# A change to a kernel

A Trainium2 kernel in raw Bass. Each change is traced through the code before it is run; then its result is given, and at the end why.

## The inputs

From the reference program:

~~~python
kernel_name = 'mk_recurrent_d1_jaxref_r8_b316b1'
~~~

The reference program's inputs, by name, type and shape:

~~~text
L0_attn_u: float32 [4, 256, 256]
L0_attn_W_in: float32 [1156, 256]
L0_attn_W_conv: float32 [640, 1, 4]
L0_attn_b_conv: float32 [640]
L0_attn_dt_bias: float32 [4]
L0_attn_A_log: float32 [4]
L0_attn_D: float32 [4]
L0_attn_norm_w: float32 [512]
L0_attn_W_out: float32 [256, 512]
L0_ffn_wg: float32 [256, 8]
L0_ffn_fc1_w: float32 [8, 256, 1024]
L0_ffn_fc1_b: float32 [8, 1024]
L0_ffn_fc2_w: float32 [8, 1024, 256]
L0_ffn_fc2_b: float32 [8, 256]
~~~

## The kernel

This version passes the check below. Parts that the changes do not touch are left out, as marked.

~~~python
from contextlib import ExitStack
import concourse.bass as bass
from concourse import mybir
F32 = mybir.dt.float32
BF16 = mybir.dt.bfloat16
I32 = mybir.dt.int32
U32 = mybir.dt.uint32
ALU = mybir.AluOpType
ACT = mybir.ActivationFunctionType
AX_X = mybir.AxisListType.X
P = 128
TAPS = 4
EPS = 1e-5
DROPPED = float(1 << 20)
def layer(nc, x, w_in_t, w_small, head_params, channel_params, w_out_t,
          fc1_w, fc1_b, fc2_w, fc2_b, out):
    TOKENS, DM = x.shape
    KD = DM // P
    TILES = TOKENS // P
    HEADS = head_params.shape[1] // 3
    DI = w_out_t.shape[0]
    HT = DI // P
    STATE = (w_in_t.shape[1] - 2 * DI - HEADS) // 2
    EXPERTS, _, HIDDEN = fc1_w.shape
    FT = HIDDEN // P
    CHOICES = 2
    CAP = CHOICES * TOKENS // EXPERTS
    SLOTS = EXPERTS * CAP
    CH = CAP // P
    REC = DM + 2
    SPAN = 512
    SPANS = TOKENS // SPAN
    TPS = SPAN // P
    SEQ = 256
    NSMALL = HEADS + EXPERTS
    CTILES = HT + 1
    assert HT == HEADS and STATE == 64 and CH == 2 and KD == 2
    slots_dram = nc.dram_tensor("expert_slots", [SLOTS, REC], F32).ap()
    moe_dram = nc.dram_tensor("moe_rows", [TOKENS, DM], F32).ap()
    with ExitStack() as ctx:
        def sb(name, shape, dt=F32):
            return ctx.enter_context(nc.sbuf_tensor(name, shape, dt))
        def sem(name):
            return ctx.enter_context(nc.semaphore(name))
        bank = [ctx.enter_context(nc.psum_tensor(f"bank{i}", [P, 512], F32)) for i in range(8)]
        x_sb = sb("x_sb", [P, TILES, DM])
        rec = sb("rec", [P, CHOICES, TILES, REC])
        xn_t = sb("xn_t", [P, KD, TOKENS])
        win = sb("win", [P, KD, w_in_t.shape[1]])
        wsmall = sb("wsmall", [P, KD, NSMALL])
        heads = sb("heads", [P, 3 * HEADS])
# ... lines 52 to 58 left out
        ident = sb("ident", [P, P])
        later = sb("later", [P, P])
        upto = sb("upto", [P, P])
        ones = sb("ones", [P, STATE])
        before16 = sb("before16", [P, P], BF16)
        ones16 = sb("ones16", [P, P], BF16)
        zeros = sb("zeros", [P, 4 * REC])
# ... lines 66 to 68 left out
        mv = sb("mv", [P, TILES, 2])
        std = sb("std", [P, TILES])
        rstd = sb("rstd", [P, TILES])
        shift = sb("shift", [P, TILES])
# ... lines 73 to 101 left out
        w1 = sb("w1", [P, 2, KD, HIDDEN])
        w2 = sb("w2", [P, 2, FT, DM])
        b1 = sb("b1", [P, 2, FT])
        b2 = sb("b2", [P, 2, DM])
        slots = sb("slots", [P, 2, CH, REC])
        slots_t = sb("slots_t", [P, 2, KD, CAP])
        hid = sb("hid", [P, FT, CAP])
        eo = sb("eo", [P, 2, CH, DM])
        gate = sb("gate", [P, 2, CH])
        row_t = sb("row_t", [P, CH])
        row_i = sb("row_i", [P, 2, CH], I32)
        moe = w1[:, :, :, :].rearrange("p u k f -> p u (k f)").rearrange("p u (t c) -> p u t c", c=DM)
        x_loaded = [sem(f"x_loaded{i}") for i in range(2)]
        small_loaded = sem("small_loaded")
        win_loaded = [sem(f"win_loaded{i}") for i in range(2)]
        wout_loaded = sem("wout_loaded")
        zeros_ready = sem("zeros_ready")
        dram_cleared = sem("dram_cleared")
        masks_ready = sem("masks_ready")
        pool_steps = sem("pool_steps")
# ... lines 122 to 125 left out
        std_ready = sem("std_ready")
        xn_ready = [sem(f"xn_ready{i}") for i in range(2)]
        shift_ready = sem("shift_ready")
        rec_copied = sem("rec_copied")
        xn_t_psum = sem("xn_t_psum")
        xn_t_ready = sem("xn_t_ready")
        small_psum = sem("small_psum")
        exp_in_ready = sem("exp_in_ready")
# ... lines 134 to 158 left out
        cb_ready = sem("cb_ready")
# ... lines 160 to 175 left out
        w_loaded = [[sem(f"w{j}_loaded{u}") for u in range(2)] for j in (1, 2)]
# ... lines 177 to 181 left out
        hid_ready = sem("hid_ready")
        fc2_psum = sem("fc2_psum")
# ... lines 184 to 198 left out
        w1_v = fc1_w.rearrange("e (k p) f -> e p k f", p=P)
        w2_v = fc2_w.rearrange("e (f p) d -> e p f d", p=P)
        HALF = TILES // 2
        STEPS = EXPERTS
# ... lines 203 to 205 left out
        def d_skip(h):
            return heads[:, 2 * HEADS + h:2 * HEADS + h + 1]
        def tap(c, j):
            return chan[:, c * TAPS + j:c * TAPS + j + 1]
        def conv_bias(c):
            return chan[:, CTILES * TAPS + c:CTILES * TAPS + c + 1]
        def norm_w(h):
            return chan[:, CTILES * TAPS + CTILES + h:CTILES * TAPS + CTILES + h + 1]
        Z = [("z", m, n) for n in range(SPANS) for m in range(HT)]
        X = [("xbc", m, n) for n in range(SPANS) for m in [HT] + list(range(HT))]
        PROJ = Z[0:5] + X[0:8] + Z[5:7] + X[8:10]+Z[7:]
        PROJ_BANKS = [0, 1, 4, 5, 6, 7]
        NPB = len(PROJ_BANKS)
        WARM_UP = 14
        DECAY_AT = 6
        PLACES_AT = 5
        XBC = [(i, m, n) for i, (kind, m, n) in enumerate(PROJ) if kind == "xbc"]
        TRANSPOSED, FC1_BANKS, FC2_BANKS, SEG, CB_THEN_Y, OUT_THEN_STATE = 0, [1, 2], [3, 4], 5, 6, 7
        NB1 = len(FC1_BANKS)
        def col0(kind, m):
            return m * P if kind == "z" else DI + m * P
        def convolved(c, n):
            return next(j for j, (_, m, nn) in enumerate(XBC) if (m, nn) == (c, n)) + 1
        block = ctx.enter_context(nc.Block())
        @block.sync
        def _(sp):
            for i in range(2):
                half = slice(i * HALF, (i + 1) * HALF)
                sp.dma_start(x_sb[:, half, :], x_v[:, half, :]).then_inc(x_loaded[i], 16)
            for n in range(2):
                c = slice(n * DI, DI if n == 0 else w_in_t.shape[1])
                sp.dma_start(win[:, :, c], win_v[:, :, c]).then_inc(win_loaded[n], 16)
            sp.wait_ge(zeros_ready, 1)
            for i in range(SLOTS // (4 * P)):
                dst = slots_dram[i * 4 * P:(i + 1) * 4 * P, :].rearrange("(p r) c -> p (r c)", p=P)
                sp.dma_start(dst, zeros[:, :]).then_inc(dram_cleared, 16)
            for i in range(TOKENS // (4 * P)):
                dst = moe_dram[i * 4 * P:(i + 1) * 4 * P, :].rearrange("(p r) c -> p (r c)", p=P)
                sp.dma_start(dst, zeros[:, 0:4 * DM]).then_inc(dram_cleared, 16)
            sp.dma_start(wout[:, :, :], w_out_t.rearrange("(h p) d -> p h d", p=P)).then_inc(wout_loaded, 16)
            def load_weights(e, u):
                sp.dma_start(w1[:, u, :, :], w1_v[e:e + 1].rearrange("e p k f -> (e p) k f")
                             ).then_inc(w_loaded[0][u], 16)
                sp.dma_start(w2[:, u, :, :], w2_v[e:e + 1].rearrange("e p f d -> (e p) f d")
                             ).then_inc(w_loaded[1][u], 16)
                sp.dma_start(b1[:, u, :], fc1_b[e:e + 1].rearrange("e p f -> (e p) f")
                             ).then_inc(bias_loaded[u], 16)
                sp.dma_start(b2[:, u, :], fc2_b[e:e + 1].to_broadcast([P, DM])
                             ).then_inc(bias_loaded[u], 16)
            def load_slots(e, u):
                sp.dma_start(slots[:, u, :, :], slots_v[e:e + 1].rearrange("e p h r -> (e p) h r")
                             ).then_inc(slots_loaded[u], 16)
            load_weights(0, 0)
            load_weights(1, 1)
            for s in scattered:
                sp.wait_ge(s, 16 * CHOICES * TILES // 4)
            load_slots(0, 0)
            load_slots(1, 1)
            for e in range(STEPS - 2):
                sp.wait_ge(slots_t_psum, e + 1)
                sp.wait_ge(slot_info, e + 1)
                load_slots(e + 2, e % 2)
                sp.wait_ge(fc2_psum, (e + 1) * CH)
                sp.wait_ge(fc2_read, CH + (e + 1) * CH)
                load_weights(e + 2, e % 2)
            for u in range(2):
# ... lines 272 to 282 left out
        def _(pool):
            done = [0]
            def step(ins):
                done[0] += 1
                return ins.then_inc(pool_steps, 1)
            nc.gpsimd.memset(zeros[:, :], 0.0).then_inc(zeros_ready, 1)
            step(nc.gpsimd.memset(ident[:, :], 0.0))
            step(nc.gpsimd.memset(later[:, :], 1.0))
            step(nc.gpsimd.memset(upto[:, :], 1.0))
            step(nc.gpsimd.memset(before16[:, :], 1.0))
            pool.wait_ge(pool_steps, 4)
            nc.gpsimd.affine_select(out=ident[:, :], in_=ident[:, :], compare_op=ALU.not_equal, fill=1.0,
                                    base=0, pattern=[[-1, P]], channel_multiplier=1).then_inc(masks_ready, 1)
            nc.gpsimd.affine_select(out=before16[:, :], in_=before16[:, :], compare_op=ALU.is_gt, fill=0.0,
                                    base=0, pattern=[[1, P]], channel_multiplier=-1).then_inc(masks_ready, 1)
            nc.gpsimd.memset(ones16[:, :], 1.0).then_inc(masks_ready, 1)
            nc.gpsimd.iota(prefer[:, :], pattern=[[-1, EXPERTS]], base=EXPERTS, channel_multiplier=0,
                           allow_small_or_imprecise_dtypes=True).then_inc(masks_ready, 1)
            nc.gpsimd.iota(slot0[:, :, :], pattern=[[0, CHOICES * TILES], [CAP, EXPERTS]], base=0,
                           channel_multiplier=0, allow_small_or_imprecise_dtypes=True).then_inc(masks_ready, 1)
            nc.gpsimd.affine_select(out=later[:, :], in_=later[:, :], compare_op=ALU.is_gt, fill=0.0,
                                    base=0, pattern=[[-1, P]], channel_multiplier=1).then_inc(masks_ready, 1)
            nc.gpsimd.affine_select(out=upto[:, :], in_=upto[:, :], compare_op=ALU.is_ge, fill=0.0,
                                    base=0, pattern=[[1, P]], channel_multiplier=-1).then_inc(masks_ready, 1)
            nc.gpsimd.memset(ones[:, :], 1.0).then_inc(masks_ready, 1)
            for k in range(CHOICES):
                nc.gpsimd.iota(rec[:, k, :, DM + 1], pattern=[[P, TILES]], base=1,
                               channel_multiplier=1, allow_small_or_imprecise_dtypes=True
                               ).then_inc(rec_copied, 1)
            for t in range(TILES):
                pool.wait_ge(xn_ready[t % 2], t // 2 + 1)
                nc.gpsimd.tensor_copy(rec[:, 1, t, 0:DM], rec[:, 0, t, 0:DM]).then_inc(rec_copied, 1)
            pool.wait_ge(rec_copied, CHOICES + TILES)
            pool.wait_ge(gates_ready, CHOICES)
            pool.wait_ge(slots_known, 1)
            pool.wait_ge(dram_cleared, 16 * (SLOTS + TOKENS) // (4 * P))
            for q in range(CHOICES * TILES):
                k, t = divmod(q, TILES)
                nc.gpsimd.indirect_dma_start(
                    out=slots_dram, out_offset=bass.IndirectOffsetOnAxis(ap=slot_i[:, q:q + 1].bitcast(U32), axis=0),
                    in_=rec[:, k, t, :], in_offset=None, bounds_check=SLOTS - 1, oob_is_err=False,
                ).then_inc(scattered[q % 4], 16)
            def stage(n):
                now = slice(n * P, (n + 1) * P)
                if n % TPS == 0:
                    pool.wait_ge(conv_read, (n // TPS + 1) * CTILES)
                if n >= 1:
                    pool.wait_ge(last_in_psum, n)
                nc.gpsimd.tensor_copy(x_chunk[:, :, :], xc[:, :, now]).then_inc(chunk_staged, 1)
                nc.gpsimd.tensor_copy(bc_chunk[:, :], bc[:, now]).then_inc(chunk_staged, 1)
                nc.gpsimd.tensor_tensor(
                    a_upto[:, :, :], a_dt[:, n, :].unsqueeze(2).to_broadcast([P, HEADS, P]),
                    upto[:, :].unsqueeze(1).to_broadcast([P, HEADS, P]), ALU.mult).then_inc(a_upto_ready, 1)
# ... lines 336 to 357 left out
        def _(act):
# ... lines 359 to 361 left out
            def act_transposed(t):
                act.wait_ge(xn_t_psum, t + 1)
                nc.scalar.copy(xn_t[:, :, t * P:(t + 1) * P],
                               bank[t % 2][:, 0:KD * P].rearrange("p (k c) -> p k c", k=KD)).then_inc(xn_t_ready, 1)
            for i in range(2):
                half = slice(i * HALF, (i + 1) * HALF)
                act.wait_ge(var_ready, i + 1)
                nc.scalar.activation(std[:, half], stat[:, 9, half], ACT.Sqrt).then_inc(std_ready, 1)
                act.wait_ge(shift_ready, i + 1)
                for t in range(i * HALF + 1, (i + 1) * HALF, 2):
                    nc.scalar.activation(rec[:, 0, t, 0:DM], x_sb[:, t, :], ACT.Identity, bias=shift[:, t:t + 1],
                                         scale=rstd[:, t:t + 1]).then_inc(xn_ready[1], 1)
                for t in range(i * HALF, (i + 1) * HALF):
                    act_transposed(t)
            act.wait_ge(small_loaded, 48)
            nc.scalar.activation(a_exp[:, :], a_log, ACT.Exp).then_inc(exp_out_ready, 1)
            act.wait_ge(exp_in_ready, 1)
            nc.scalar.activation(ex[:, :, :], lg[:, :, :], ACT.Exp).then_inc(exp_out_ready, 1)
            act.wait_ge(exp_in_ready, 2)
            nc.scalar.activation(dtw[:, 2, :, :], dtw[:, 1, :, :], ACT.Exp).then_inc(exp_out_ready, 1)
            def conv_silu(j):
                _, m, n = XBC[j]
                act.wait_ge(conv_ready, j + 1)
                dst = bc[:, n * SPAN:(n + 1) * SPAN] if m == HT else xc[:, m, n * SPAN:(n + 1) * SPAN]
                nc.scalar.activation(dst, conv[:, j % 4, :], ACT.Silu, bias=conv_bias(m)).then_inc(conv_read, 1)
                if m == HT:
                    act.wait_ge(conv_read, j + 1)
                    act.dma_start(c_low[:, n * SPAN:(n + 1) * SPAN], bc[STATE:2 * STATE, n * SPAN:(n + 1) * SPAN]
                                  ).then_inc(c_moved[n], 16)
            j = 0
            for i, (kind, m, n) in enumerate(PROJ):
                if i == PLACES_AT + 4:
                    act.wait_ge(decay_psum, 1)
                    nc.scalar.activation(decay[:, :, :], bank[2][:, 0:TILES * HEADS].rearrange("p (t h) -> p t h", h=HEADS),
                                         ACT.Exp).then_inc(decay_ready, 1)
# ... lines 397 to 407 left out
                    j += 1
            for j in range(len(XBC) - 4, len(XBC)):
                conv_silu(j)
            def act_step(n, pair, u, first=False):
                act.wait_ge(bias_loaded[u], (pair + 1) * 32)
                for f in range(FT):
                    act.wait_ge(fc1_psum, n * FT + f + 1)
                    nc.scalar.activation(hid[:, f, :], bank[FC1_BANKS[f % NB1]][:, 0:CAP], ACT.Gelu,
                                         bias=b1[:, u, f:f + 1]).then_inc(hid_ready, 1)
                    if f == 2 and not first:
                        act_square(n - 1)
                if not first:
                    act_store(n - 1)
                act.wait_ge(seg_psum, n + 1)
                nc.scalar.activation(mix[:, :, :], bank[SEG][:, :].rearrange("p (h l) -> p h l", h=HEADS),
                                     ACT.Exp).then_inc(seg_ready, 1)
                act.wait_ge(last_in_psum, n + 1)
                low = bank[OUT_THEN_STATE][0:STATE, :].rearrange("p (h l) -> p h l", h=HEADS)
                if u == 0:
                    nc.scalar.copy(b_tok[:, :], bank[OUT_THEN_STATE][:, 0:STATE]).then_inc(b_tok_ready, 1)
                    act.wait_ge(state_psum, pair + 1)
                    nc.scalar.copy(state[:, :, :], low).then_inc(state_ready, 1)
                else:
                    nc.scalar.activation(c_dec[:, :, :], low, ACT.Exp).then_inc(cexp_ready, 1)
            def act_square(n):
                act.wait_ge(g_ready, n + 1)
                nc.scalar.square(gsq[:, :, :], g[:, :, :]).then_inc(gsq_ready, 1)
            def act_store(n):
                act.wait_ge(s_psum, n + 1)
                nc.scalar.copy(s_out[:, bass.ds(n, 1), :].rearrange("p a c -> p (a c)"),
                               bank[OUT_THEN_STATE][:, 0:DM + 1]).then_inc(s_ready, 1)
            act_step(0, 0, 0, first=True)
            with act.Fori(0, STEPS // 2 - 1) as i:
                act_step(i * 2 + 1, i, 1)
                act_step(i * 2 + 2, i + 1, 0)
            act_step(STEPS - 1, STEPS // 2 - 1, 1)
            act_square(STEPS - 1)
            act_store(STEPS - 1)
            for i in range(4):
                t = slice(2 * i, 2 * i + 2)
                act.wait_ge(moe_loaded[i], 16)
                nc.scalar.activation(moe[:, 1, t, :], moe[:, 0, t, :], ACT.Silu).then_inc(moe_silu, 1)
        @block.vector
        def _(dve):
            chained = [0]
            def link(ins):
                chained[0] += 1
                ins.then_inc(dve_steps, 1)
                dve.wait_ge(dve_steps, chained[0])
            def step(ins):
                chained[0] += 1
                ins.then_inc(dve_steps, 1)
            V = nc.vector
            def stats(i):
                dve.wait_ge(x_loaded[i], 16)
                for t in range(i * HALF, (i + 1) * HALF):
                    step(V.bn_stats(bn[:, t, :], x_sb[:, t, :]))
                dve.wait_ge(dve_steps, chained[0])
                for t in range(i * HALF, (i + 1) * HALF):
                    step(V.bn_aggr(mv[:, t, :], bn[:, t, :]))
                dve.wait_ge(dve_steps, chained[0])
                half = slice(i * HALF, (i + 1) * HALF)
                V.tensor_scalar(stat[:, 9, half], mv[:, half, 1], EPS, None, ALU.add).then_inc(var_ready, 1)
            def normalise(i):
                half = slice(i * HALF, (i + 1) * HALF)
                dve.wait_ge(std_ready, i + 1)
                link(V.reciprocal(rstd[:, half], std[:, half]))
                V.scalar_tensor_tensor(shift[:, half], mv[:, half, 0], -1.0, rstd[:, half], ALU.mult, ALU.mult
                                       ).then_inc(shift_ready, 1)
                for t in range(i * HALF, (i + 1) * HALF, 2):
                    V.tensor_scalar(rec[:, 0, t, 0:DM], x_sb[:, t, :], mv[:, t, 0:1], rstd[:, t:t + 1],
                                    ALU.subtract, ALU.mult).then_inc(xn_ready[0], 1)
            stats(0)
            normalise(0)
            stats(1)
            normalise(1)
            def over_e(a):
                return a.unsqueeze(2).to_broadcast([P, a.shape[1], EXPERTS])
            small = bank[3][:, 0:TILES * NSMALL].rearrange("p (t c) -> p t c", c=NSMALL)
            logits = small[:, :, HEADS:NSMALL]
# ... lines 488 to 491 left out
            e_, d_, z_, z2, p_ = (dtw[:, n, :, :] for n in (2, 3, 4, 5, 6))
            dve.wait_ge(small_psum, 1)
            dve.wait_ge(small_loaded, 48)
            dve.wait_ge(masks_ready, 8)
            r_count, d_count = [0], [0]
            def r(ins):
                r_count[0] += 1
                ins.then_inc(router_steps, 1)
            def d(ins):
                d_count[0] += 1
                ins.then_inc(dt_steps, 1)
            def after_r():
                dve.wait_ge(router_steps, r_count[0])
            def after_d():
                dve.wait_ge(dt_steps, d_count[0])
# ... lines 507 to 580 left out
            after_r()
            for k in range(CHOICES):
                V.tensor_tensor(rec[:, k, :, DM], top[k], stat[:, 7, :], ALU.mult).then_inc(gates_ready, 1)
            dve.wait_ge(place_psum, 1)
            places = bank[2][:, 0:P].rearrange("p (q e) -> p q e", e=EXPERTS)
            link(V.tensor_scalar(place[:, 0, :, :], places, float(CAP), DROPPED, ALU.is_ge, ALU.mult))
            link(V.tensor_tensor(place[:, 1, :, :], places, place[:, 0, :, :], ALU.add))
# ... lines 588 to 590 left out
            V.tensor_copy(slot_i[:, :], slot_f[:, :]).then_inc(slots_known, 1)
            def dve_slots(e, pair, u):
                dve.wait_ge(slots_t_psum, e + 1)
                V.tensor_copy(slots_t[:, u, :, :], bank[TRANSPOSED][:, :].rearrange("p (k s) -> p k s", k=KD)
                              ).then_inc(slots_t_ready, 1)
                dve.wait_ge(slots_loaded[u], (pair + 1) * 16)
                dve.wait_ge(eo_free, e + 1)
                V.tensor_copy(gate[:, u, :], slots[:, u, :, DM])
                V.tensor_scalar(row_t[:, :], slots[:, u, :, DM + 1], 0.0, DROPPED, ALU.is_equal, ALU.mult
                                ).then_inc(row_step, 1)
                dve.wait_ge(row_step, e + 1)
                V.scalar_tensor_tensor(row_i[:, u, :], slots[:, u, :, DM + 1], -1.0, row_t[:, :],
                                       ALU.add, ALU.add).then_inc(slot_info, 1)
# ... lines 604 to 623 left out
            def dve_step(n, pair, u, first=False, last=False):
# ... lines 625 to 628 left out
                def per_step(a):
                    return a[:, bass.ds(n, 1), :].rearrange("p a h -> p (a h)").unsqueeze(2).to_broadcast([P, HEADS, P])
# ... lines 631 to 643 left out
                                    c_low[:, now].unsqueeze(1).to_broadcast([STATE, HEADS, P]), ALU.mult
                                    ).then_inc(cdec_ready, 1)
                if not last:
                    dve_slots(n + 1, pair + u, 1 - u)
                for h in range(CH):
                    if last and h == CH - 1:
                        dve_gated(n, now)
                    dve.wait_ge(fc2_psum, n * CH + h + 1)
                    V.tensor_tensor(eo[:, u, h, :], bank[FC2_BANKS[h]][:, 0:DM], b2[:, u, :], ALU.add
                                    ).then_inc(fc2_read, 1)
# ... lines 654 to 658 left out
            def dve_gated(n, now):
                dve.wait_ge(y_psum, n + 1)
                for h in range(HT):
                    V.scalar_tensor_tensor(g[:, h, :], xc[:, h, now], d_skip(h), bank[CB_THEN_Y][:, h * P:(h + 1) * P],
                                           ALU.mult, ALU.add).then_inc(y_read, 1)
                dve.wait_ge(y_read, n * HT + HT)
                V.tensor_tensor(g[:, :, :], g[:, :, :], zs[:, :, now], ALU.mult).then_inc(g_ready, 1)
            def sum_squares(n):
                dve.wait_ge(gsq_ready, n + 1)
                V.tensor_reduce(gsum[:, :], gsq[:, :, :].rearrange("p h l -> p l h"), AX_X, ALU.add
                                ).then_inc(gsum_ready, 1)
# ... lines 670 to 699 left out
        def _(pe):
            T = nc.tensor
            pe.wait_ge(zeros_ready, 1)
            for _ in range(WARM_UP):
                T.matmul(bank[7][:, 0:P], zeros[:, 0:P], zeros[:, 0:P], start=True, stop=True)
            pe.wait_ge(masks_ready, 8)
            pe.wait_ge(small_loaded, 48)
            def small_products(t):
                pe.wait_ge(xn_t_ready, t + 1)
                for k in range(KD):
                    last = T.matmul(bank[3][:, t * NSMALL:(t + 1) * NSMALL], xn_t[:, k, t * P:(t + 1) * P],
                                    wsmall[:, k, :], start=(k == 0), stop=(k == KD - 1))
                return last
            for t in range(TILES):
                pe.wait_ge(xn_ready[t % 2], t // 2 + 1)
                if t >= 2:
                    pe.wait_ge(xn_t_ready, t - 1)
                for k in range(KD):
                    last = T.transpose(bank[t % 2][:, k * P:(k + 1) * P], rec[:, 0, t, k * P:(k + 1) * P], ident[:, :])
                last.then_inc(xn_t_psum, 1)
                if t >= 2:
                    small_products(t - 2)
            small_products(TILES - 2)
            small_products(TILES - 1).then_inc(small_psum, 1)
            def place_products():
                pe.wait_ge(hot_ready, 1)
                q = CHOICES * TILES
                rows = hot[:, :, :]
                T.matmul(bank[2][:, 0:q * EXPERTS], before16[:, :], rows.rearrange("p q e -> p (q e)"),
                         start=True, stop=False)
                for n in range(q - 1):
                    dst = bank[2][:, (n + 1) * EXPERTS:q * EXPERTS].rearrange("p (q e) -> p q e", e=EXPERTS)
                    last = T.matmul(dst, ones16[:, :],
                                    hot[:, n, :].unsqueeze(1).to_broadcast([P, q - 1 - n, EXPERTS]),
                                    start=False, stop=(n == q - 2))
                last.then_inc(place_psum, 1)
            def slots_transposed(e, pair, u):
                pe.wait_ge(slots_loaded[u], (pair + 1) * 16)
                for k in range(KD):
                    for h in range(CH):
                        last = T.transpose(bank[TRANSPOSED][:, k * CAP + h * P:k * CAP + (h + 1) * P],
                                           slots[:, u, h, k * P:(k + 1) * P], ident[:, :])
                last.then_inc(slots_t_psum, 1)
            def projected_read(i):
                kind, m, n = PROJ[i]
                if kind == "z":
                    pe.wait_ge(z_ready, Z.index((kind, m, n)) + 1)
                else:
                    pe.wait_ge(conv_ready, convolved(m, n))
            for i, (kind, m, n) in enumerate(PROJ):
                pe.wait_ge(win_loaded[0 if kind == "z" else 1], 16)
                if i == PLACES_AT:
                    place_products()
                if i == PLACES_AT + 4:
                    pe.wait_ge(a_dt_ready, 1)
# ... lines 755 to 762 left out
                for k in range(KD):
                    last = T.matmul(bank[PROJ_BANKS[i % NPB]][:, :], win[:, k, c:c + P], xn_t[:, k, n * SPAN:(n + 1) * SPAN],
                                    start=(k == 0), stop=(k == KD - 1))
                last.then_inc(proj_psum, 1)
            def fc1(n, pair, u, tiles=range(FT)):
                pe.wait_ge(slots_t_ready, n + 1)
                pe.wait_ge(w_loaded[0][u], (pair + 1) * 16)
                for f in tiles:
                    pe.wait_ge(hid_ready, n * FT + f + 1)
                    for k in range(KD):
                        last = T.matmul(bank[FC1_BANKS[f % NB1]][:, 0:CAP], w1[:, u, k, f * P:(f + 1) * P],
                                        slots_t[:, u, k, :], start=(k == 0), stop=(k == KD - 1))
                    last.then_inc(fc1_psum, 1)
            def fc2(n, u, h):
                pe.wait_ge(fc2_read, n * CH + h + 1)
                for f in range(FT):
                    if h == 0:
                        pe.wait_ge(hid_ready, n * FT + NB1 + f + 1)
                    last = T.matmul(bank[FC2_BANKS[h]][:, 0:DM], hid[:, f, h * P:(h + 1) * P], w2[:, u, f, :],
                                    start=(f == 0), stop=(f == FT - 1))
                last.then_inc(fc2_psum, 1)
            def out_proj(n):
                dst = bank[OUT_THEN_STATE]
                pe.wait_ge(g_ready, n + 1)
                for h in range(HT):
                    T.matmul(dst[:, 0:DM], g[:, h, :], wout[:, h, :], start=(h == 0), stop=(h == HT - 1))
                pe.wait_ge(gsum_ready, n + 1)
                T.matmul(dst[:, DM:DM + 1], gsum[:, :], ones[:, 0:1], start=True, stop=True).then_inc(s_psum, 1)
            def chunk_inputs(n, pair, u, first):
# ... lines 792 to 808 left out
                if u == 0:
                    T.transpose(bank[OUT_THEN_STATE][:, 0:P], bc_chunk[:, :], ident[:, :]).then_inc(last_in_psum, 1)
                else:
                    T.matmul(bank[OUT_THEN_STATE][0:STATE, :], ones[:, :], steps,
                             start=True, stop=True).then_inc(last_in_psum, 1)
            def chunk_state(pair):
                pe.wait_ge(xd_ready, pair + 1)
                pe.wait_ge(b_tok_ready, pair + 1)
                T.matmul(bank[OUT_THEN_STATE][0:STATE, :], b_tok[:, :], xd[:, :, :].rearrange("p h l -> p (h l)"),
                         start=True, stop=True).then_inc(state_psum, 1)
            def chunk_y(n, pair, u):
                pe.wait_ge(xs_ready, n + 1)
                pe.wait_ge(mix_ready, n + 1)
                if u == 1:
                    pe.wait_ge(state_ready, pair + 1)
                    pe.wait_ge(cdec_ready, pair + 1)
                for h in range(HEADS):
                    dst = bank[CB_THEN_Y][:, h * P:(h + 1) * P]
                    last = T.matmul(dst, xs[:, h, :], mix[:, h, :], start=True, stop=(u == 0))
                    if u == 1:
                        last = T.matmul(dst, state[:, h, :], c_dec[:, h, :], start=False, stop=True)
                last.then_inc(y_psum, 1)
            def pe_step(n, pair, u, first=False, last=False):
# ... lines 832 to 844 left out
                if u == 0:
                    pe.wait_ge(xd_ready, pair + 1)
                if not last:
                    slots_transposed(n + 1, pair + u, 1 - u)
                pe.wait_ge(w_loaded[1][u], (pair + 1) * 16)
                fc2(n, u, 0)
                if u == 0:
                    chunk_state(pair)
                if last:
                    chunk_y(n, pair, u)
                fc2(n, u, 1)
                if u == 1:
                    pe.wait_ge(cexp_ready, pair + 1)
                if not last:
                    chunk_y(n, pair, u)
            for i in range(2):
                projected_read(len(PROJ) - NPB + i)
            pe.wait_ge(decay_ready, 1)
# ... lines 863 to 871 left out
def kernel(**inputs):
# ... lines 873 to 898 left out
    args = [nc.dram_tensor(k, v.shape, mybir.dt.from_np(v.dtype), kind="ExternalInput").ap() for k, v in arrays.items()]
    args.append(nc.dram_tensor("out", arrays["x"].shape, F32, kind="ExternalOutput").ap())
# ... lines 901 to 904 left out
~~~

## The check

Each version is built for the chip and then run in the instruction-level simulator with its race detector on. The run must end, and the outputs must be finite and agree with the reference within bounds. A version can fail by a data race, a semaphore race, a deadlock, NaN or inf, wrong values, a read of memory that it has not written, or a refusal by the build. The simulator fills memory that was never written with NaN and refuses most reads of bytes that still belong to an earlier tile.

## Change 1, to the kernel above

~~~diff
--- before.py
+++ after.py
@@ -5,12 +5,15 @@
 BF16 = mybir.dt.bfloat16
 I32 = mybir.dt.int32
 U32 = mybir.dt.uint32
+F16 = mybir.dt.float16
 ALU = mybir.AluOpType
 ACT = mybir.ActivationFunctionType
 AX_X = mybir.AxisListType.X
 P = 128
 TAPS = 4
 EPS = 1e-5
+XN_SCALE = 1024.0
+EXP1 = float(1 << 23)
 DROPPED = float(1 << 20)
 def layer(nc, x, w_in_t, w_small, head_params, channel_params, w_out_t,
           fc1_w, fc1_b, fc2_w, fc2_b, out):
@@ -28,6 +31,7 @@
     SLOTS = EXPERTS * CAP
     CH = CAP // P
     REC = DM + 2
+    PARTS = 2
     SPAN = 512
     SPANS = TOKENS // SPAN
     TPS = SPAN // P
@@ -45,6 +49,7 @@
         bank = [ctx.enter_context(nc.psum_tensor(f"bank{i}", [P, 512], F32)) for i in range(8)]
         x_sb = sb("x_sb", [P, TILES, DM])
         rec = sb("rec", [P, CHOICES, TILES, REC])
+        ident16 = sb("ident16", [P, P], F16)
         xn_t = sb("xn_t", [P, KD, TOKENS])
         win = sb("win", [P, KD, w_in_t.shape[1]])
         wsmall = sb("wsmall", [P, KD, NSMALL])
@@ -59,7 +64,7 @@
         ident = sb("ident", [P, P])
         later = sb("later", [P, P])
         upto = sb("upto", [P, P])
-        ones = sb("ones", [P, STATE])
+        ones = sb("ones", [P, P])
         before16 = sb("before16", [P, P], BF16)
         ones16 = sb("ones16", [P, P], BF16)
         zeros = sb("zeros", [P, 4 * REC])
@@ -104,13 +109,19 @@
         b1 = sb("b1", [P, 2, FT])
         b2 = sb("b2", [P, 2, DM])
         slots = sb("slots", [P, 2, CH, REC])
-        slots_t = sb("slots_t", [P, 2, KD, CAP])
+        slots_t = sb("slots_t", [P, 2, PARTS, KD, CAP], F16)
         hid = sb("hid", [P, FT, CAP])
+        w1s = sb("w1s", [P, 2, PARTS, KD, HIDDEN], F16)
+        squares = sb("squares", [P, 2])
+        scales = sb("scales", [P, 2, 3])
         eo = sb("eo", [P, 2, CH, DM])
         gate = sb("gate", [P, 2, CH])
         row_t = sb("row_t", [P, CH])
         row_i = sb("row_i", [P, 2, CH], I32)
         moe = w1[:, :, :, :].rearrange("p u k f -> p u (k f)").rearrange("p u (t c) -> p u t c", c=DM)
+        xn = hid[:, :, :].rearrange("p f s -> p (f s)").rearrange("p (t c) -> p t c", c=DM)
+        halves = [[rec[:, 0, t, 0:DM].bitcast(F16)[:, part * DM:(part + 1) * DM] for part in range(PARTS)]
+                  for t in range(TILES)]
         x_loaded = [sem(f"x_loaded{i}") for i in range(2)]
         small_loaded = sem("small_loaded")
         win_loaded = [sem(f"win_loaded{i}") for i in range(2)]
@@ -126,7 +137,16 @@
         std_ready = sem("std_ready")
         xn_ready = [sem(f"xn_ready{i}") for i in range(2)]
         shift_ready = sem("shift_ready")
+        rec_numbered = sem("rec_numbered")
+        high_ready = sem("high_ready")
+        low_ready = sem("low_ready")
         rec_copied = sem("rec_copied")
+        squares_ready = sem("squares_ready")
+        squares_psum = sem("squares_psum")
+        exponent_ready = sem("exponent_ready")
+        scale_ready = sem("scale_ready")
+        w1_high = sem("w1_high")
+        w1_split = sem("w1_split")
         xn_t_psum = sem("xn_t_psum")
         xn_t_ready = sem("xn_t_ready")
         small_psum = sem("small_psum")
@@ -222,6 +242,8 @@
         XBC = [(i, m, n) for i, (kind, m, n) in enumerate(PROJ) if kind == "xbc"]
         TRANSPOSED, FC1_BANKS, FC2_BANKS, SEG, CB_THEN_Y, OUT_THEN_STATE = 0, [1, 2], [3, 4], 5, 6, 7
         NB1 = len(FC1_BANKS)
+        FIRST_SUM = bank[3][:, TILES * NSMALL:TILES * NSMALL + 1]
+        PRODUCTS = [(0, 0), (0, 1), (1, 0)]
         def col0(kind, m):
             return m * P if kind == "z" else DI + m * P
         def convolved(c, n):
@@ -235,6 +257,10 @@
             for n in range(2):
                 c = slice(n * DI, DI if n == 0 else w_in_t.shape[1])
                 sp.dma_start(win[:, :, c], win_v[:, :, c]).then_inc(win_loaded[n], 16)
+            def load_w1(e, u):
+                sp.dma_start(w1[:, u, :, :], w1_v[e:e + 1].rearrange("e p k f -> (e p) k f")
+                             ).then_inc(w_loaded[0][u], 16)
+            load_w1(0, 0)
             sp.wait_ge(zeros_ready, 1)
             for i in range(SLOTS // (4 * P)):
                 dst = slots_dram[i * 4 * P:(i + 1) * 4 * P, :].rearrange("(p r) c -> p (r c)", p=P)
@@ -244,8 +270,6 @@
                 sp.dma_start(dst, zeros[:, 0:4 * DM]).then_inc(dram_cleared, 16)
             sp.dma_start(wout[:, :, :], w_out_t.rearrange("(h p) d -> p h d", p=P)).then_inc(wout_loaded, 16)
             def load_weights(e, u):
-                sp.dma_start(w1[:, u, :, :], w1_v[e:e + 1].rearrange("e p k f -> (e p) k f")
-                             ).then_inc(w_loaded[0][u], 16)
                 sp.dma_start(w2[:, u, :, :], w2_v[e:e + 1].rearrange("e p f d -> (e p) f d")
                              ).then_inc(w_loaded[1][u], 16)
                 sp.dma_start(b1[:, u, :], fc1_b[e:e + 1].rearrange("e p f -> (e p) f")
@@ -255,6 +279,10 @@
             def load_slots(e, u):
                 sp.dma_start(slots[:, u, :, :], slots_v[e:e + 1].rearrange("e p h r -> (e p) h r")
                              ).then_inc(slots_loaded[u], 16)
+            load_w1(1, 1)
+            for _ in range(1):
+                sp.wait_ge(low_ready, TILES)
+                sp.dma_start(rec[:, 1, :, 0:DM], rec[:, 0, :, 0:DM]).then_inc(rec_copied, 16)
             load_weights(0, 0)
             load_weights(1, 1)
             for s in scattered:
@@ -262,6 +290,8 @@
             load_slots(0, 0)
             load_slots(1, 1)
             for e in range(STEPS - 2):
+                sp.wait_ge(w1_split, e + 1)
+                load_w1(e + 2, e % 2)
                 sp.wait_ge(slots_t_psum, e + 1)
                 sp.wait_ge(slot_info, e + 1)
                 load_slots(e + 2, e % 2)
@@ -287,11 +317,14 @@
                 return ins.then_inc(pool_steps, 1)
             nc.gpsimd.memset(zeros[:, :], 0.0).then_inc(zeros_ready, 1)
             step(nc.gpsimd.memset(ident[:, :], 0.0))
+            step(nc.gpsimd.memset(ident16[:, :], 0.0))
             step(nc.gpsimd.memset(later[:, :], 1.0))
             step(nc.gpsimd.memset(upto[:, :], 1.0))
             step(nc.gpsimd.memset(before16[:, :], 1.0))
-            pool.wait_ge(pool_steps, 4)
+            pool.wait_ge(pool_steps, 5)
             nc.gpsimd.affine_select(out=ident[:, :], in_=ident[:, :], compare_op=ALU.not_equal, fill=1.0,
+                                    base=0, pattern=[[-1, P]], channel_multiplier=1).then_inc(masks_ready, 1)
+            nc.gpsimd.affine_select(out=ident16[:, :], in_=ident16[:, :], compare_op=ALU.not_equal, fill=1.0,
                                     base=0, pattern=[[-1, P]], channel_multiplier=1).then_inc(masks_ready, 1)
             nc.gpsimd.affine_select(out=before16[:, :], in_=before16[:, :], compare_op=ALU.is_gt, fill=0.0,
                                     base=0, pattern=[[1, P]], channel_multiplier=-1).then_inc(masks_ready, 1)
@@ -308,16 +341,19 @@
             for k in range(CHOICES):
                 nc.gpsimd.iota(rec[:, k, :, DM + 1], pattern=[[P, TILES]], base=1,
                                channel_multiplier=1, allow_small_or_imprecise_dtypes=True
-                               ).then_inc(rec_copied, 1)
+                               ).then_inc(rec_numbered, 1)
             for t in range(TILES):
                 pool.wait_ge(xn_ready[t % 2], t // 2 + 1)
-                nc.gpsimd.tensor_copy(rec[:, 1, t, 0:DM], rec[:, 0, t, 0:DM]).then_inc(rec_copied, 1)
-            pool.wait_ge(rec_copied, CHOICES + TILES)
+                nc.gpsimd.tensor_scalar(halves[t][0], xn[:, t, :], XN_SCALE, None, ALU.mult).then_inc(high_ready, 1)
+            pool.wait_ge(rec_numbered, CHOICES)
+            pool.wait_ge(low_ready, TILES)
             pool.wait_ge(gates_ready, CHOICES)
             pool.wait_ge(slots_known, 1)
             pool.wait_ge(dram_cleared, 16 * (SLOTS + TOKENS) // (4 * P))
             for q in range(CHOICES * TILES):
                 k, t = divmod(q, TILES)
+                if q == TILES:
+                    pool.wait_ge(rec_copied, 16)
                 nc.gpsimd.indirect_dma_start(
                     out=slots_dram, out_offset=bass.IndirectOffsetOnAxis(ap=slot_i[:, q:q + 1].bitcast(U32), axis=0),
                     in_=rec[:, k, t, :], in_offset=None, bounds_check=SLOTS - 1, oob_is_err=False,
@@ -369,7 +405,7 @@
                 nc.scalar.activation(std[:, half], stat[:, 9, half], ACT.Sqrt).then_inc(std_ready, 1)
                 act.wait_ge(shift_ready, i + 1)
                 for t in range(i * HALF + 1, (i + 1) * HALF, 2):
-                    nc.scalar.activation(rec[:, 0, t, 0:DM], x_sb[:, t, :], ACT.Identity, bias=shift[:, t:t + 1],
+                    nc.scalar.activation(xn[:, t, :], x_sb[:, t, :], ACT.Identity, bias=shift[:, t:t + 1],
                                          scale=rstd[:, t:t + 1]).then_inc(xn_ready[1], 1)
                 for t in range(i * HALF, (i + 1) * HALF):
                     act_transposed(t)
@@ -379,6 +415,17 @@
             nc.scalar.activation(ex[:, :, :], lg[:, :, :], ACT.Exp).then_inc(exp_out_ready, 1)
             act.wait_ge(exp_in_ready, 2)
             nc.scalar.activation(dtw[:, 2, :, :], dtw[:, 1, :, :], ACT.Exp).then_inc(exp_out_ready, 1)
+            def act_squares(e, pair, u, first=False):
+                act.wait_ge(w_loaded[0][u], (pair + 1) * 16)
+                if not first:
+                    act.wait_ge(squares_psum, e)
+                nc.scalar.activation(w1s[:, u, 0, :, :], w1[:, u, :, :], ACT.Square, accum_out=squares[:, 0:1]
+                                     ).then_inc(squares_ready, 1)
+            def act_high(e, u):
+                act.wait_ge(scale_ready, e * 2 + 2)
+                act.wait_ge(squares_ready, e + 1)
+                nc.scalar.activation(w1s[:, u, 0, :, :], w1[:, u, :, :], ACT.Copy, scale=scales[:, u, 1:2]
+                                     ).then_inc(w1_high, 1)
             def conv_silu(j):
                 _, m, n = XBC[j]
                 act.wait_ge(conv_ready, j + 1)
@@ -388,8 +435,11 @@
                     act.wait_ge(conv_read, j + 1)
                     act.dma_start(c_low[:, n * SPAN:(n + 1) * SPAN], bc[STATE:2 * STATE, n * SPAN:(n + 1) * SPAN]
                                   ).then_inc(c_moved[n], 16)
+            act_squares(0, 0, 0, first=True)
             j = 0
             for i, (kind, m, n) in enumerate(PROJ):
+                if i == 2:
+                    act_high(0, 0)
                 if i == PLACES_AT + 4:
                     act.wait_ge(decay_psum, 1)
                     nc.scalar.activation(decay[:, :, :], bank[2][:, 0:TILES * HEADS].rearrange("p (t h) -> p t h", h=HEADS),
@@ -408,14 +458,16 @@
                     j += 1
             for j in range(len(XBC) - 4, len(XBC)):
                 conv_silu(j)
-            def act_step(n, pair, u, first=False):
+            def act_step(n, pair, u, first=False, last=False):
                 act.wait_ge(bias_loaded[u], (pair + 1) * 32)
                 for f in range(FT):
                     act.wait_ge(fc1_psum, n * FT + f + 1)
                     nc.scalar.activation(hid[:, f, :], bank[FC1_BANKS[f % NB1]][:, 0:CAP], ACT.Gelu,
-                                         bias=b1[:, u, f:f + 1]).then_inc(hid_ready, 1)
+                                         bias=b1[:, u, f:f + 1], scale=scales[:, u, 2:3]).then_inc(hid_ready, 1)
                     if f == 2 and not first:
                         act_square(n - 1)
+                if not last:
+                    act_squares(n + 1, pair + u, 1 - u)
                 if not first:
                     act_store(n - 1)
                 act.wait_ge(seg_psum, n + 1)
@@ -425,10 +477,13 @@
                 low = bank[OUT_THEN_STATE][0:STATE, :].rearrange("p (h l) -> p h l", h=HEADS)
                 if u == 0:
                     nc.scalar.copy(b_tok[:, :], bank[OUT_THEN_STATE][:, 0:STATE]).then_inc(b_tok_ready, 1)
+                    act_high(n + 1, 1 - u)
                     act.wait_ge(state_psum, pair + 1)
                     nc.scalar.copy(state[:, :, :], low).then_inc(state_ready, 1)
                 else:
                     nc.scalar.activation(c_dec[:, :, :], low, ACT.Exp).then_inc(cexp_ready, 1)
+                    if not last:
+                        act_high(n + 1, 1 - u)
             def act_square(n):
                 act.wait_ge(g_ready, n + 1)
                 nc.scalar.square(gsq[:, :, :], g[:, :, :]).then_inc(gsq_ready, 1)
@@ -440,7 +495,7 @@
             with act.Fori(0, STEPS // 2 - 1) as i:
                 act_step(i * 2 + 1, i, 1)
                 act_step(i * 2 + 2, i + 1, 0)
-            act_step(STEPS - 1, STEPS // 2 - 1, 1)
+            act_step(STEPS - 1, STEPS // 2 - 1, 1, last=True)
             act_square(STEPS - 1)
             act_store(STEPS - 1)
             for i in range(4):
@@ -475,12 +530,33 @@
                 V.scalar_tensor_tensor(shift[:, half], mv[:, half, 0], -1.0, rstd[:, half], ALU.mult, ALU.mult
                                        ).then_inc(shift_ready, 1)
                 for t in range(i * HALF, (i + 1) * HALF, 2):
-                    V.tensor_scalar(rec[:, 0, t, 0:DM], x_sb[:, t, :], mv[:, t, 0:1], rstd[:, t:t + 1],
+                    V.tensor_scalar(xn[:, t, :], x_sb[:, t, :], mv[:, t, 0:1], rstd[:, t:t + 1],
                                     ALU.subtract, ALU.mult).then_inc(xn_ready[0], 1)
+            def low_parts(tiles):
+                for t in tiles:
+                    dve.wait_ge(high_ready, t + 1)
+                    V.scalar_tensor_tensor(halves[t][1], xn[:, t, :], XN_SCALE, halves[t][0], ALU.mult, ALU.subtract
+                                           ).then_inc(low_ready, 1)
+            def dve_scale(e, u, sums):
+                dve.wait_ge(squares_psum, e + 1)
+                V.tensor_scalar(scales[:, u, 0:1].bitcast(U32), sums.bitcast(U32), 24, None,
+                                ALU.logical_shift_right).then_inc(exponent_ready, 1)
+                dve.wait_ge(exponent_ready, e + 1)
+                j = scales[:, u, 0:1].bitcast(I32)
+                V.tensor_scalar(scales[:, u, 1:2].bitcast(I32), j, -EXP1, float(127 + 77) * EXP1, ALU.mult, ALU.add
+                                ).then_inc(scale_ready, 1)
+                V.tensor_scalar(scales[:, u, 2:3].bitcast(I32), j, EXP1, float(127 - 77 - 10) * EXP1, ALU.mult, ALU.add
+                                ).then_inc(scale_ready, 1)
+            def dve_low(e, u):
+                dve.wait_ge(scale_ready, e * 2 + 2)
+                dve.wait_ge(w1_high, e + 1)
+                V.scalar_tensor_tensor(w1s[:, u, 1, :, :], w1[:, u, :, :], scales[:, u, 1:2], w1s[:, u, 0, :, :],
+                                       ALU.mult, ALU.subtract).then_inc(w1_split, 1)
             stats(0)
             normalise(0)
             stats(1)
             normalise(1)
+            low_parts(range(HALF))
             def over_e(a):
                 return a.unsqueeze(2).to_broadcast([P, a.shape[1], EXPERTS])
             small = bank[3][:, 0:TILES * NSMALL].rearrange("p (t c) -> p t c", c=NSMALL)
@@ -492,7 +568,7 @@
             e_, d_, z_, z2, p_ = (dtw[:, n, :, :] for n in (2, 3, 4, 5, 6))
             dve.wait_ge(small_psum, 1)
             dve.wait_ge(small_loaded, 48)
-            dve.wait_ge(masks_ready, 8)
+            dve.wait_ge(masks_ready, 9)
             r_count, d_count = [0], [0]
             def r(ins):
                 r_count[0] += 1
@@ -581,6 +657,9 @@
             after_r()
             for k in range(CHOICES):
                 V.tensor_tensor(rec[:, k, :, DM], top[k], stat[:, 7, :], ALU.mult).then_inc(gates_ready, 1)
+            low_parts(range(HALF, TILES))
+            dve_scale(0, 0, FIRST_SUM)
+            dve_low(0, 0)
             dve.wait_ge(place_psum, 1)
             places = bank[2][:, 0:P].rearrange("p (q e) -> p q e", e=EXPERTS)
             link(V.tensor_scalar(place[:, 0, :, :], places, float(CAP), DROPPED, ALU.is_ge, ALU.mult))
@@ -591,7 +670,7 @@
             V.tensor_copy(slot_i[:, :], slot_f[:, :]).then_inc(slots_known, 1)
             def dve_slots(e, pair, u):
                 dve.wait_ge(slots_t_psum, e + 1)
-                V.tensor_copy(slots_t[:, u, :, :], bank[TRANSPOSED][:, :].rearrange("p (k s) -> p k s", k=KD)
+                V.tensor_copy(slots_t[:, u, :, :, :].rearrange("p a k s -> p (a k s)"), bank[TRANSPOSED][:, :].bitcast(F16)
                               ).then_inc(slots_t_ready, 1)
                 dve.wait_ge(slots_loaded[u], (pair + 1) * 16)
                 dve.wait_ge(eo_free, e + 1)
@@ -644,7 +723,9 @@
                                     c_low[:, now].unsqueeze(1).to_broadcast([STATE, HEADS, P]), ALU.mult
                                     ).then_inc(cdec_ready, 1)
                 if not last:
+                    dve_scale(n + 1, 1 - u, bank[CB_THEN_Y][:, P:P + 1])
                     dve_slots(n + 1, pair + u, 1 - u)
+                    dve_low(n + 1, 1 - u)
                 for h in range(CH):
                     if last and h == CH - 1:
                         dve_gated(n, now)
@@ -702,7 +783,7 @@
             pe.wait_ge(zeros_ready, 1)
             for _ in range(WARM_UP):
                 T.matmul(bank[7][:, 0:P], zeros[:, 0:P], zeros[:, 0:P], start=True, stop=True)
-            pe.wait_ge(masks_ready, 8)
+            pe.wait_ge(masks_ready, 9)
             pe.wait_ge(small_loaded, 48)
             def small_products(t):
                 pe.wait_ge(xn_t_ready, t + 1)
@@ -715,7 +796,7 @@
                 if t >= 2:
                     pe.wait_ge(xn_t_ready, t - 1)
                 for k in range(KD):
-                    last = T.transpose(bank[t % 2][:, k * P:(k + 1) * P], rec[:, 0, t, k * P:(k + 1) * P], ident[:, :])
+                    last = T.transpose(bank[t % 2][:, k * P:(k + 1) * P], xn[:, t, k * P:(k + 1) * P], ident[:, :])
                 last.then_inc(xn_t_psum, 1)
                 if t >= 2:
                     small_products(t - 2)
@@ -735,11 +816,16 @@
                 last.then_inc(place_psum, 1)
             def slots_transposed(e, pair, u):
                 pe.wait_ge(slots_loaded[u], (pair + 1) * 16)
-                for k in range(KD):
-                    for h in range(CH):
-                        last = T.transpose(bank[TRANSPOSED][:, k * CAP + h * P:k * CAP + (h + 1) * P],
-                                           slots[:, u, h, k * P:(k + 1) * P], ident[:, :])
+                for h in range(CH):
+                    rows = slots[:, u, h, 0:DM].bitcast(F16)
+                    for k in range(PARTS * KD):
+                        last = T.transpose(bank[TRANSPOSED][:, :].bitcast(F16)[:, k * CAP + h * P:k * CAP + (h + 1) * P],
+                                           rows[:, k * P:(k + 1) * P], ident16[:, :])
                 last.then_inc(slots_t_psum, 1)
+            def weight_squares(e, sums):
+                pe.wait_ge(squares_ready, e + 1)
+                T.matmul(sums, ones[:, :], squares[:, 0:1],
+                         start=True, stop=True).then_inc(squares_psum, 1)
             def projected_read(i):
                 kind, m, n = PROJ[i]
                 if kind == "z":
@@ -748,6 +834,9 @@
                     pe.wait_ge(conv_ready, convolved(m, n))
             for i, (kind, m, n) in enumerate(PROJ):
                 pe.wait_ge(win_loaded[0 if kind == "z" else 1], 16)
+                if i == 2:
+                    pe.wait_ge(exp_in_ready, 2)
+                    weight_squares(0, FIRST_SUM)
                 if i == PLACES_AT:
                     place_products()
                 if i == PLACES_AT + 4:
@@ -766,12 +855,14 @@
                 last.then_inc(proj_psum, 1)
             def fc1(n, pair, u, tiles=range(FT)):
                 pe.wait_ge(slots_t_ready, n + 1)
-                pe.wait_ge(w_loaded[0][u], (pair + 1) * 16)
+                pe.wait_ge(w1_split, n + 1)
                 for f in tiles:
                     pe.wait_ge(hid_ready, n * FT + f + 1)
                     for k in range(KD):
-                        last = T.matmul(bank[FC1_BANKS[f % NB1]][:, 0:CAP], w1[:, u, k, f * P:(f + 1) * P],
-                                        slots_t[:, u, k, :], start=(k == 0), stop=(k == KD - 1))
+                        for a, b in PRODUCTS:
+                            last = T.matmul(bank[FC1_BANKS[f % NB1]][:, 0:CAP], w1s[:, u, a, k, f * P:(f + 1) * P],
+                                            slots_t[:, u, b, k, :], start=(k == 0 and (a, b) == PRODUCTS[0]),
+                                            stop=(k == KD - 1 and (a, b) == PRODUCTS[-1]))
                     last.then_inc(fc1_psum, 1)
             def fc2(n, u, h):
                 pe.wait_ge(fc2_read, n * CH + h + 1)
@@ -809,16 +900,18 @@
                 if u == 0:
                     T.transpose(bank[OUT_THEN_STATE][:, 0:P], bc_chunk[:, :], ident[:, :]).then_inc(last_in_psum, 1)
                 else:
-                    T.matmul(bank[OUT_THEN_STATE][0:STATE, :], ones[:, :], steps,
+                    T.matmul(bank[OUT_THEN_STATE][0:STATE, :], ones[:, 0:STATE], steps,
                              start=True, stop=True).then_inc(last_in_psum, 1)
             def chunk_state(pair):
                 pe.wait_ge(xd_ready, pair + 1)
                 pe.wait_ge(b_tok_ready, pair + 1)
                 T.matmul(bank[OUT_THEN_STATE][0:STATE, :], b_tok[:, :], xd[:, :, :].rearrange("p h l -> p (h l)"),
                          start=True, stop=True).then_inc(state_psum, 1)
-            def chunk_y(n, pair, u):
+            def chunk_y(n, pair, u, last):
                 pe.wait_ge(xs_ready, n + 1)
                 pe.wait_ge(mix_ready, n + 1)
+                if not last:
+                    pe.wait_ge(scale_ready, (n + 2) * 2)
                 if u == 1:
                     pe.wait_ge(state_ready, pair + 1)
                     pe.wait_ge(cdec_ready, pair + 1)
@@ -845,18 +938,20 @@
                 if u == 0:
                     pe.wait_ge(xd_ready, pair + 1)
                 if not last:
+                    pe.wait_ge(cb_ready, n + 1)
+                    weight_squares(n + 1, bank[CB_THEN_Y][:, P:P + 1])
                     slots_transposed(n + 1, pair + u, 1 - u)
                 pe.wait_ge(w_loaded[1][u], (pair + 1) * 16)
                 fc2(n, u, 0)
                 if u == 0:
                     chunk_state(pair)
                 if last:
-                    chunk_y(n, pair, u)
+                    chunk_y(n, pair, u, last)
                 fc2(n, u, 1)
                 if u == 1:
                     pe.wait_ge(cexp_ready, pair + 1)
                 if not last:
-                    chunk_y(n, pair, u)
+                    chunk_y(n, pair, u, last)
             for i in range(2):
                 projected_read(len(PROJ) - NPB + i)
             pe.wait_ge(decay_ready, 1)
~~~

### Trace

1. The hunks, in order.
 - Constants: `F16`, `XN_SCALE`, `EXP1`, `PARTS = 2`.
 - SBUF: new `ident16`, `w1s`, `squares`, `scales`; `ones` widened to [P,P]; `slots_t` becomes F16 with a parts axis; `xn` aliases `hid`; `halves` are F16 views of `rec`.
 - Ten semaphores added, plus `FIRST_SUM` (bank 3) and `PRODUCTS`.
 - Sync: `load_w1` split out of `load_weights`; a DMA replaces the Pool copy of `rec[:,0]` to `rec[:,1]`; the loop gains a `w1_split` wait.
 - Pool: `ident16` mask, five `pool_steps`, nine `masks_ready`, the high halves, new waits before the scatter.
 - Scalar: `xn` output, `act_squares`, `act_high`, Gelu scale.
 - Vector: `low_parts`, `dve_scale`, `dve_low`, F16 slot copy.
 - Tensor: F16 transposes, `weight_squares`, three products in `fc1`, extra waits in `chunk_y` and `pe_step`.

2. Sizes. KD=2 gives DM=256. The moe view with 8 tiles gives TILES=8, TOKENS=1024, HIDDEN=1024, FT=8. CH=2 gives CAP=256, EXPERTS=STEPS=8. `bank[SEG]` gives HEADS=4. NSMALL=12, so `FIRST_SUM` is column 96 of bank 3, past the 96 small columns. `w1s` is 2·2·2·1024·2 = 16384 bytes; `slots_t` stays 4096; `ident16` and `ones` add 256 each; 32 more for the rest. Growth is near 17 KiB. Several allocations are left out, so no total can be formed.

3. Mask counts. `step` runs on ident, ident16, later, upto, before16: 5, matching `pool.wait_ge(pool_steps, 5)`. `masks_ready` gets ident, ident16, before16, ones16, prefer, slot0, later, upto, ones: 9, matching both printed waits.

4. Does `xn` on `hid` collide? `xn` is 8×256 fp32, exactly `hid`. Writers are Vector (even t) and Scalar (odd t). Pool reads after `xn_ready[t % 2]` reaches t//2+1; Tensor reads after the same wait. Vector reads after `high_ready` t+1, which carries both writers. The first Gelu into `hid` waits `fc1_psum` 1, which needs `slots_t_ready`, hence the slot loads, the scatters and `low_ready` 8. The transposes reached Scalar through `xn_t_psum`. Every reader is ahead.

5. The records. `halves[t][0]` and `[1]` are F16 columns 0:256 and 256:512 of 1 KiB, filling `0:DM`. Values xn·1024 of a few thousand fit F16. Could the fp32 view be NaN when the DMA carries it? That needs bits 14..7 of the odd half all set, which implies an F16 inf or NaN; finite halves never give it. Pool waits `low_ready` 8, `rec_numbered` 2 (two iotas), `gates_ready` 2, and at q=8 `rec_copied` 16 from the one DMA. The DMA writes `rec[:,1,:,0:DM]`; gates and numbers use columns 256 and 257, so bytes are disjoint.

6. Start-up cycle? Sync stops at `low_ready` 8. Vector's second `low_parts` follows the gates; tiles 4..7 need only Pool, which needs only `xn_ready`. `load_w1(0, 0)` is already queued. Scalar's `act_squares(0)` follows the two Exps and needs `w_loaded[0][0]` 16. Tensor runs projections 0 and 1, then waits `exp_in_ready` 2 and `squares_ready` 1. Vector's `dve_scale(0)` gets `squares_psum` 1 and raises `scale_ready` to 2. Scalar, after projections 0 and 1, runs `act_high(0)`; Vector then finishes `dve_low`. Tensor reaches i=5 on untouched projection banks and supplies `place_psum`. No cycle in the printed lines; the router body is left out.

7. Bank 3. The wait `exp_in_ready` 2 must lie after Vector's last read of `small`. The reading lines are left out; the printed names (logits feeding `lg`, then `dtw`) fit that order. `fc2(0)` later overwrites bank 3 only after Gelus of step 0, hence after `w1_split` 1 and the read of `FIRST_SUM`.

8. Scale arithmetic. With S the sum of squares and E its exponent, shift by 24 gives j=E//2. Column 1 is (204−j)·2^23, bits of 2^(77−j); column 2 is (j+40)·2^23, bits of 2^(j−87), the inverse times 2^−10, undoing XN_SCALE. The Trainium skill's vector page says the ALU computes in fp32 and integers are exact below 2^24; are these larger numbers exact? They are small integers times 2^23, exactly representable. For j near 68 the result is about 1.1e9, inside int32. The bound: |w| ≤ sqrt(S) < 2^((E−126)/2), so scaled |w| < 2^14.5, below the F16 maximum. `ones[:, :]` by `squares[:, 0:1]` puts the sum on all 128 partitions. The shift is separated from its readers by `exponent_ready`.

9. F16 transposes. Rows are [P,512]; k=0..3 at columns k·256+h·128, up to 1024 F16, one 2 KiB bank. The k index is part·2+kd, the same order as `slots_t` `(a k s)`. The skill's PSUM page says a transpose of 2-byte elements writes pairs as whole words and lands right for even, aligned unit-step runs; 128 columns from even starts qualify. Input, identity and output are all F16. Vector only reads this bank.

10. `fc1`. Six matmuls per tile; start only at k=0,(0,0), stop only at k=1,(1,0). High·high, high·low and low·high leave out only low·low, near 2^−22 relative. The Gelu scale comes before the bias, so b1 is unscaled. Good.

11. Steady loop, step n=1 (u=1, pair=0). Gelus wait `fc1_psum` 9..16. `act_squares(2, 1, 0)` waits `w_loaded[0][0]` 32: Sync issues `load_w1(2,0)` after `w1_split` 1, available. It waits `squares_psum` 2, given in step 0. Its write to `w1s[:,0,0]` follows `fc1(0)`, and `dve_low(0)` precedes that. Tensor waits `cb_ready` 2, `squares_ready` 3, writes bank 6 column 128. Vector raises `scale_ready` to 6. `chunk_y` waits (1+2)·2=6, so Y cannot overwrite the sum early. `act_high(2)` waits 2·2+2=6. `dve_low` waits `w1_high` 3 and gives `w1_split` 3. Step 6 gives e=7 with `w_loaded[0][1]` 64, four loads; step 7 skips all by `last`.

12. Does Scalar block Vector or Tensor? In u=0, `act_high` comes after `b_tok_ready` and before `state_psum`; the sum matmul precedes `chunk_state`, and needs only `xd_ready` and squares. In u=1, the `c_dec` Exp precedes `act_high`, so Vector's c_dec multiply is free before `dve_scale`. `fc2` needs only hid and earlier reads. No cycle, given that the left-out part of `pe_step` holds the rest of `fc1(n)`; `fc2(n, u, 0)` follows and needs it.

13. Bank 6. `cb_ready` n+1 should mark Vector's read of CB; no printed Scalar line reads bank 6, and Pool cannot. Its increment is left out. `start=True` clears bits, not data, and Y begins with its own start.

14. Reuse. `scales[:,1-u]` is rewritten after `squares_psum` n+2, itself after Gelus of n, hence past Gelus of n−1. `w1[:,u]` is reloaded after `w1_split`, past Square, high and low reads. The moe alias comes after the last step; `w1_split` 8 precedes `fc1(7)`.

15. Weighing. Nothing found fails on the printed lines. The riskiest new access is the sum in bank 6 column 128, closed by `pe.wait_ge(scale_ready, (n + 2) * 2)` after it and `cb_ready` before it. Residual risk lies in bank 3's unseen readers, the SBUF total and the builder's view of the shift. The forecast is a pass.

Verdict before the run: it passes the check (chance of passing: 79 in 100).

### Result

The version passed the check.

## Why change 1 passed

A near version failed with a data race:

~~~text
PsumBankConflict: PSUM bank conflict (core 0): DVE READ(bank3) and the earlier PE WRITE(bank3) both use PSUM bank 3, partitions 0-31, and nothing orders them: the earlier instruction is PE instruction #180 and engine DVE is only synchronized with PE instructions through #164.
Prior Instruction I-1530 :  PE Matmult wait:S[hid_ready]>=10 out=[dt.float32@bank3_set:[[512, 128], [1, 256]]] in=[dt.float32@w2_set+1792:[[4096, 128], [1, 256]], dt.float32@hid_set+1792:[[2048, 128], [1, 128]]] start_tensor_calc=False stop_tensor_calc=True tile_size=(128, 128) tile_position=(0, 0)  update:S[fc2_psum]++1
[cut]
~~~

From that version to this one (the hunks that bear on the fault; 3 others are left out):

~~~diff
--- before.py
+++ after.py
@@ -537,7 +538,7 @@
                     V.scalar_tensor_tensor(halves[t][1], xn[:, t, :], XN_SCALE, halves[t][0], ALU.mult, ALU.subtract
                                            ).then_inc(low_ready, 1)
-            def dve_scale(e, u):
+            def dve_scale(e, u, sums):
                 dve.wait_ge(squares_psum, e + 1)
-                V.tensor_scalar(scales[:, u, 0:1].bitcast(U32), bank[FC2_BANKS[0]][:, DM:DM + 1].bitcast(U32), 24, None,
+                V.tensor_scalar(scales[:, u, 0:1].bitcast(U32), sums.bitcast(U32), 24, None,
                                 ALU.logical_shift_right).then_inc(exponent_ready, 1)
                 dve.wait_ge(exponent_ready, e + 1)
@@ -723,5 +724,5 @@
                                     ).then_inc(cdec_ready, 1)
                 if not last:
-                    dve_scale(n + 1, 1 - u)
+                    dve_scale(n + 1, 1 - u, bank[CB_THEN_Y][:, P:P + 1])
                     dve_slots(n + 1, pair + u, 1 - u)
                     dve_low(n + 1, 1 - u)
@@ -822,7 +823,7 @@
                                            rows[:, k * P:(k + 1) * P], ident16[:, :])
                 last.then_inc(slots_t_psum, 1)
-            def weight_squares(e):
+            def weight_squares(e, sums):
                 pe.wait_ge(squares_ready, e + 1)
-                T.matmul(bank[FC2_BANKS[0]][:, DM:DM + 1], ones[:, :], squares[:, 0:1],
+                T.matmul(sums, ones[:, :], squares[:, 0:1],
                          start=True, stop=True).then_inc(squares_psum, 1)
             def projected_read(i):
@@ -906,7 +908,9 @@
                 T.matmul(bank[OUT_THEN_STATE][0:STATE, :], b_tok[:, :], xd[:, :, :].rearrange("p h l -> p (h l)"),
                          start=True, stop=True).then_inc(state_psum, 1)
-            def chunk_y(n, pair, u):
+            def chunk_y(n, pair, u, last):
                 pe.wait_ge(xs_ready, n + 1)
                 pe.wait_ge(mix_ready, n + 1)
+                if not last:
+                    pe.wait_ge(scale_ready, (n + 2) * 2)
                 if u == 1:
                     pe.wait_ge(state_ready, pair + 1)
@@ -935,5 +939,6 @@
                     pe.wait_ge(xd_ready, pair + 1)
                 if not last:
-                    weight_squares(n + 1)
+                    pe.wait_ge(cb_ready, n + 1)
+                    weight_squares(n + 1, bank[CB_THEN_Y][:, P:P + 1])
                     slots_transposed(n + 1, pair + u, 1 - u)
                 pe.wait_ge(w_loaded[1][u], (pair + 1) * 16)
@@ -942,10 +947,10 @@
                     chunk_state(pair)
                 if last:
-                    chunk_y(n, pair, u)
+                    chunk_y(n, pair, u, last)
                 fc2(n, u, 1)
                 if u == 1:
                     pe.wait_ge(cexp_ready, pair + 1)
                 if not last:
-                    chunk_y(n, pair, u)
+                    chunk_y(n, pair, u, last)
             for i in range(2):
                 projected_read(len(PROJ) - NPB + i)
~~~

The place most easily broken is the weight sum's PSUM bank. Vector reads the sum while Tensor moves on, so Tensor's next write to that bank must wait for the read.

In the near version the sum for step n+1 sat in `bank[FC2_BANKS[0]]`, bank 3, column DM. Tensor then issued eight transposes into bank 0 and `fc2(n, u, 0)` into bank 3, waiting only on `slots_loaded`, `fc2_read`, `hid_ready` and w2. The message names that write: `hid_ready`>=10, w2 offset 1792 and hid offset 1792 give n=0, h=0, f=7. Counting back from #180, eight fc2 matmuls and eight transposes reach #164, the `weight_squares(1)` matmul. The DVE reader is likely the shift in `dve_scale(1, 1)`, which waits `squares_psum` 2; the message does not print it.

The passing version uses bank 6, column 128. The next Tensor write there is `chunk_y`, held by `pe.wait_ge(scale_ready, (n + 2) * 2)`. `scale_ready` comes after `exponent_ready`, so after the read. `pe.wait_ge(cb_ready, n + 1)` guards the earlier side; its increment is not printed. The first sum stays in bank 3, behind `exp_in_ready` 2.

The deciding rule is from the message and the Trainium skill's PSUM page: accesses by two engines to one bank and quadrant need ordering even at different columns.

On a chip. No chip run of this version is shown, and a pass in the simulator leaves that open.

The trace in hindsight. Step 11 decided it, with step 13: `chunk_y` waits for 6 after Vector raises `scale_ready` to 6.

False steps: 1, "Ten semaphores added": nine are. 6, "follows the two Exps": three Exps are printed before `act_squares(0, 0, 0, first=True)`, into `a_exp`, `ex` and `dtw`; and "untouched projection banks": the first five use 0, 1, 4, 5, 6, and banks 0 and 1 had held the `xn` transposes; `small_products(TILES - 1)` waits `xn_t_ready` 8. 12, the sum matmul "needs only `xd_ready` and squares": it also waits `cb_ready` n+1; and "`fc2` needs only hid and earlier reads": `w_loaded[1][u]` is waited for too.

Steps 6, 7, 12 and 13 rested partly on left-out lines. The pass settles the SBUF total, the builder's acceptance of the shift, and, for the simulator, the unseen bank 3 and bank 6 readers.

To carry over. When a small extra result is parked in a spare column of a PSUM bank, check that its reader is ordered before the other engine's next write anywhere in that bank, not merely to that column.
